# A change to a kernel

A Trainium2 kernel in raw Bass. Each change is traced through the code before it is run; then its result is given, and at the end why.

## The inputs

The reference program's inputs, by name, type and shape:

~~~text
L0_attn_src: float32 [4, 1024, 128]
L0_attn_ln1_g: float32 [128]
L0_attn_ln1_b: float32 [128]
L0_attn_ln2_g: float32 [128]
L0_attn_ln2_b: float32 [128]
L0_attn_W1: float32 [128, 512]
L0_attn_b1: float32 [512]
L0_attn_W2: float32 [512, 128]
L0_attn_b2: float32 [128]
L0_ffn_gate_w: float32 [8, 128]
L0_ffn_w1: float32 [8, 512, 128]
L0_ffn_b1: float32 [8, 512]
L0_ffn_w2: float32 [8, 128, 512]
L0_ffn_b2: float32 [8, 128]
L0_ffn_sw1: float32 [512, 128]
L0_ffn_sb1: float32 [512]
L0_ffn_sw2: float32 [128, 512]
L0_ffn_sb2: float32 [128]
L0_c: float32 [4, 128]
L0_wmod: float32 [128, 768]
~~~

## The kernel

This version passes the check below. Parts that the changes do not touch are left out, as marked.

~~~python
from contextlib import ExitStack
import concourse.bass as bass
from concourse import mybir
F32 = mybir.dt.float32
F16 = mybir.dt.float16
U8 = mybir.dt.uint8
BF16 = mybir.dt.bfloat16
I32 = mybir.dt.int32
ALU = mybir.AluOpType
ACT = mybir.ActivationFunctionType
AX = mybir.AxisListType
P = 128
D = 128
F = 512
B = 4
S = 1024
NT = 32
NU = 8
NX = 9
EPS = 1e-5
BIG = -1e9
TOKS = 256
CAP = NT * P + TOKS
ROW = D + 2
NTL = 2 * NT * P // TOKS + 7
SHARED = NX - 1
NSC = 16
NSTG = 2
NR, NY, NG, NM = 6, 4, 3, 14
NW = (NTL + 7) // 8
FIRST, ALIAS, COUNTS, EXPERTS = -22, 67, 83, 86
LATE = {3: dict(h2_T=57, gate=58, route_a=59, route_x=59, route_b=60, route_p=61, route_c=62, dispatch=62),
# ... lines 33 to 40 left out
SHARED_AT = [67, 68, 71, 73, 74, 75, 76, 77, 78, 79, 80, 81, 82, 83, 84, 85]
def steps(at, period=8, count=NU, late=None, later=0):
    out = {}
    for u in range(count):
        k = LATE[u][late] + later if late in LATE.get(u, ()) else at + period * u
        out.setdefault(k, []).append(u)
    return out
VALUES, MAX_A, MAX_B, MAX_C = (steps(k, 4, 16) for k in (-5, -2, -2, -1))
KEYS = {-15: [0], -14: [1], -13: [2], **{4 * n - 8: [n] for n in range(3, 16)}}
PAIRS = steps(-1, 2, NT)
AHEAD = 6
MASKS, ZEROS = {-17: 0, -14: 1, -12: 2}, {-18: 0, -16: 1, -14: 2}
LN1_A, LN1_N, LN1_B, LN1_C, LN1_D = (
    {k + (8 * u if u > 1 else u): [u] for u in range(NU)} for k in (-22, -19, -18, -16, -15))
RESIDUAL = steps(9)
# ... lines 56 to 58 left out
FF_R, FF_RB = steps(18, late="ff_r"), steps(20, late="ff_rb")
# ... lines 60 to 63 left out
GATE, ROUTE_A, ROUTE_X = steps(35, late="gate"), steps(36, late="route_a"), steps(37, late="route_x")
ROUTE_B, ROUTE_P, ROUTE_C = steps(38, late="route_b"), steps(39, late="route_p"), steps(40, late="route_c")
DISPATCH = [steps(41 + t, late="dispatch", later=t) for t in range(4)]
ATT_A, ATT_B = steps(3, 2, NT), steps(4, 2, NT)
LOAD, SPLIT = steps(-8, 2, 2 + 2 * NX), steps(-6, 2, 2 + 2 * NX)
MODULATE, GATES = steps(-12, 1, B - 1), steps(3, 16, B)
NSH = 2 * NU
NQ = NSH + NTL
TILE = {SHARED_AT[q] if q < NSH else EXPERTS + q - NSH: q for q in range(NQ + 3)}
LAST = max(TILE)
def adaln_block_kernel(nc, src, c_t, wmod, ln1_g, ln1_b, ln2_g, ln2_b, aw1, ab1, aw2, ab2,
                       gate_t, w1_t, b1_t, w2_t, b2_r, out):
    ctx = ExitStack()
    with ctx:
        def sb(name, shape, dt=F32, stack=ctx):
            return stack.enter_context(nc.sbuf_tensor(name, shape, dt))
        def sem(name):
            return ctx.enter_context(nc.semaphore(name))
        V, A, T, G, Y = nc.vector, nc.scalar, nc.tensor, nc.gpsimd, nc.sync
        X = sb("X", [P, NT, D])
        H = sb("H", [P, NT, D])
        MOD = sb("MOD", [P, B, 7, D])
        SA, CA1, GA, SB, CB1, GB, BA = range(7)
# ... lines 87 to 101 left out
        nidx = sb("nidx", [2, 1])
        stg = sb("stg", [P, NSTG, F])
        ident = sb("ident", [P, P])
        id16 = sb("id16", [P, P], F16)
        own = sb("own", [64, 64], F16)
        far = sb("far", [64, P], F16)
        edge = sb("edge", [P, 2, P], BF16)
# ... lines 109 to 113 left out
        PAY = sb("PAY", [P, 2, 4, 2, ROW], I32)
        RT = sb("RT", [P, 2, 4, 5, 8])
        OO = sb("OO", [P, 2, 2, 4, 8])
        MB = sb("MB", [P, 2, 4, 8], BF16)
        gs = sb("gs", [P, 2, 4, 4])
        gs8 = sb("gs8", [P, 2, 8])
        SLF = sb("SLF", [P, 2, 2, 4])
        SL = sb("SL", [P, 2, 2, 4], I32)
        CAR = sb("CAR", [P, 8])
        CARB = sb("CARB", [P, 8], BF16)
        TOK = sb("TOK", [P, NT, 2], I32)
        codes = sb("codes", [P, 8])
        eoff = sb("eoff", [P, 8])
        lower = sb("lower", [P, P], BF16)
        onesb = sb("onesb", [P, P], BF16)
        xh = sb("xh", [P, F], F16)
        xl = sb("xl", [P, F], F16)
        r32 = sb("r32", [P, 2, F])
        rh0 = sb("rh0", [P, 4, F], F16)
        rl0 = sb("rl0", [P, 4, F], F16)
        ps = [ctx.enter_context(nc.psum_tensor(f"ps{i}", [P, 512], F32)) for i in range(8)]
        SM, ST, VO = ps[0:2], ps[2:4], ps[4]
        MISC = [*ps[5:8], VO, *SM, *ST]
        tg = sb("tg", [P, 2, 2, D])
        misc0 = ExitStack()
        ct = sb("ct", [P, 4], F32, misc0)
        sT = sb("sT", [P, 4], F32, misc0)
        sE = sb("sE", [P, 4], F32, misc0)
        sBc = sb("sBc", [P, 4, P], F32, misc0)
# ... lines 143 to 147 left out
        PT = sb("PT", [P, 2, 2, F], F32, att)
        OS = sb("OS", [P, 2, 2, 2, 64], F32, att)
        atile = sb("atile", [P, 2, D], F32, att)
        mx = sb("mx", [P, 2, 4, 8], F32, att)
        nm = sb("nm", [P, 8, 4], F16, att)
        nmT = sb("nmT", [32, 128], F16, att)
        rden = sb("rden", [P, 2, 8, 2], F32, att)
        VW = sb("VW", [P, 2, 2, 2, D], F32, att)
        VP = sb("VP", [P, 2, 2, 8, 48], F32, att)
        hTh = sb("hTh", [P, 2, F], F16, att)
        hTl = sb("hTl", [P, 2, F], F16, att)
        QB = sb("QB", [P, 3, 8, 4, 2, 64], F16, att)
        KS = sb("KS", [P, 3, 2, 8, 256], F16, att)
# ... lines 161 to 165 left out
        tri = sb("tri", [1, 8, 8])
# ... lines 167 to 173 left out
        EID = sb("EID", [1, NW], I32)
# ... lines 175 to 177 left out
        RWI = sb("RWI", [1, 8 * NW], I32)
# ... lines 179 to 181 left out
        PADR = sb("PADR", [P, 2, ROW], I32)
        XM = sb("XM", [P, NTL, 2, 2], I32)
# ... lines 184 to 188 left out
        YB = sb("YB", [P, NT, D])
        keys_d = nc.dram_tensor("scr_keys", (3, 8, 2, 8, B * S), F16, kind="Internal").ap()
        queries_d = nc.dram_tensor("scr_queries", (16, 3, 8, 2, 8, 256), F16, kind="Internal").ap()
        values_d = nc.dram_tensor("scr_values", (B * S, D), F32, kind="Internal").ap()
        rows_d = nc.dram_tensor("scr_rows", (8 * CAP + TOKS, ROW), I32, kind="Internal").ap()
        back_d = nc.dram_tensor("scr_back", (2 * NT * P, D), F32, kind="Internal").ap()
        d_x = [sem(f"d_x{u}") for u in range(NU)]
        d_ct, d_wm, d_rows, d_small = sem("d_ct"), sem("d_wm"), sem("d_rows"), sem("d_small")
        d_stg = [sem(f"d_stg{i}") for i in range(NSTG)]
        d_hT = sem("d_hT")
        d_hq = [sem(f"d_hq{i}") for i in range(2)]
        d_kept = sem("d_kept")
        d_keys = [sem(f"d_keys{i}") for i in range(3)]
        d_values = [sem(f"d_values{i}") for i in range(2)]
        d_max = sem("d_max")
# ... lines 204 to 208 left out
        d_back = [sem(f"d_back{u}") for u in range(NU)]
        c_made = sem("c_made")
        MADE = {name: n + 1 for n, name in enumerate(
            "half id own far onesb edge nidx vp id16 ones lower tok codes gt iota tri padr".split())}
        m_full = [sem(f"m_full{i}") for i in range(8)]
        m_free = [sem(f"m_free{i}") for i in range(8)]
        s_sm, s_st, s_vo = sem("s_sm"), sem("s_st"), sem("s_vo")
        a_sig, a_b2, a_hi, a_split, a_exp, a_vp, a_os, a_pay, a_ex = (
            sem(f"a_{n}") for n in "sig b2 hi split exp vp os pay ex".split())
        a_norm = [sem(f"a_norm{i}") for i in range(4)]
        s_dve = sem("s_dve")
        v_sig, v_silu, v_edge, v_b2, v_own, v_mod, v_gate, v_max, v_nm, v_rest, v_res = (
            sem(f"v_{n}") for n in "sig silu edge b2 own mod gate max nm rest res".split())
        v_lm, v_mb, v_slots, v_car, v_pad, v_eid, v_rwi, v_xT, v_g, v_y, v_out, v_x2 = (
            sem(f"v_{n}") for n in "lm mb slots car pad eid rwi xT g y out x2".split())
        v_seed = [sem(f"v_seed{i}") for i in range(4)]
        v_scaled = [sem(f"v_scaled{i}") for i in range(4)]
        v_shifted = [sem(f"v_shifted{i}") for i in range(4)]
        s_pool = sem("s_pool")
        p_split, p_xb, p_att, p_rest, p_tok, p_zero = (
            sem(f"p_{n}") for n in "split xb att rest tok zero".split())
        p_rstd = [sem(f"p_rstd{i}") for i in range(4)]
        p_shifted = [sem(f"p_shifted{i}") for i in range(4)]
        def sent_back(u, c):
            first = NT * P * c + F * u
            return back_d[first:first + F, :].rearrange("(p t) d -> p t d", t=4)
        def bc(v):
            return v.unsqueeze(1).broadcast_to([P, 4, D])
        def unit(t, u):
            return t[:, 4 * u:4 * u + 4, :]
# ... lines 239 to 243 left out
        def staged(n):
            s = stg[:, n % NSTG, :]
            return s.rearrange("p (j d) -> p j d", d=D) if len(pieces[n][1].shape) == 3 else s
        bank_of = {}
        def bank(*use):
            return MISC[bank_of[use][0]]
        def full(*use):
            i, before = bank_of[use]
            return m_full[i], before + 1
        def freed(*use):
            i, before = bank_of[use]
            return m_free[i], before + 1
        def frees(*use):
            return m_free[bank_of[use][0]]
        def first_half(n):
            return n % 4 == 0
        def last_half(n):
            return n % 4 == 3
        def stored(n):
            return n // 2 + (2 if n % 2 and not last_half(n) else 1)
        def values_landed(n):
            return 16 * sum(3 if first_half(i) or last_half(i) else 2 for i in range(n % 2, n + 1, 2))
        def norm_on_scalar(u):
            return u < NU - 2
        wflat1 = [w[:].rearrange("p e f -> p (e f)").bitcast(U8) for w in (w1h, w1l)]
        w2f = w2c[:].rearrange("p e j h d -> p (e j h d)").bitcast(U8)
        b2f = b2s[:].rearrange("p e d -> p (e d)").bitcast(U8)
        b1f = b1c[:].rearrange("p e j -> p (e j)")
        def turned(u):
            return unit(H, u).rearrange("p t d -> p (t d)").bitcast(F16).rearrange("p (h n) -> p h n", h=2)
        LAG = dict(first=0, rest=1, second=2, send=3)
        def tile_of(step, part):
            q = TILE.get(step, -1) - LAG[part]
            return q if 0 <= q < NQ else None
        def tensor_program():
            ring = [0, 1, 2]
            used = [0] * 8
            def hold(i, use):
                bank_of[use] = i, used[i]
                if used[i]:
                    T.wait_ge(m_free[i], used[i])
                used[i] += 1
                return MISC[i]
            def take(*use):
                ring.append(ring.pop(0))
                return hold(ring[-1], use)
            def fill(ins, *use):
                ins.then_inc(m_full[bank_of[use][0]], 1)
            def window(k):
                n, c = k // 4, k % 4
                return lambda rows, g: KS[0:rows, n % 3, c % 2, g, P * (c // 2):P * (c // 2) + P]
            def queries(k):
                n, c = k // 4, k % 4
                return lambda rows, g: QB[0:rows, n % 3, g, c].rearrange("p h q -> p (h q)")
            def beyond(k):
                return {0: 0, 15: 1}.get(k % 16)
            def scores(k):
                n, c = k // 4, k % 4
                keys, query, v = window(k), queries(k), beyond(k)
                if c == 0:
                    T.wait_ge(d_max, 16 * (n + 1))
                for hf in range(2):
                    if k:
                        T.wait_ge(a_exp, 2 * (k - 1) + hf + 1)
                    if v is not None:
                        T.matmul(ST[hf][:].rearrange("p (g x) -> p g x", x=P), edge[:, v],
                                 onesb[:].unsqueeze(1).broadcast_to([P, 4, P]), start=True, stop=False,
                                 skip_group_check=True)
                    for gg in range(4):
                        t = T.matmul(ST[hf][:, P * gg:P * gg + P], keys(121, 4 * hf + gg), query(121, 4 * hf + gg),
                                     start=v is None, stop=True, skip_group_check=True)
                    t.then_inc(s_st, 1)
            def weigh(k):
                T.wait_ge(a_exp, 2 * k + 2)
                T.wait_ge(a_vp, k // 2 + 1)
                if k:
                    T.wait_ge(a_os, k)
                for r in range(2):
                    for hh in range(2):
                        for j in range(4):
                            t = T.matmul(VO[32 * j:32 * j + 32, 64 * r:64 * r + 64],
                                         VP[:, (k // 2) % 2, k % 2, 4 * r + j, 16 * hh:16 * hh + 32],
                                         PT[:, k % 2, r, P * j + 64 * hh:P * j + 64 * hh + 64],
                                         start=(hh == 0), stop=(hh == 1), tile_position=(0, 32 * j), skip_group_check=True)
                t.then_inc(s_vo, 1)
            def smax(k):
# ... lines 330 to 337 left out
                for hf in range(2):
                    if k:
                        T.wait_ge(v_max, 2 * (k - 1) + hf + 1)
                    if v is not None:
                        T.matmul(SM[hf][:].rearrange("p (g x) -> p g x", x=P), onesb[:],
                                 edge[:, v].unsqueeze(1).broadcast_to([P, 4, P]), start=True, stop=False,
                                 skip_group_check=True)
                    for gg in range(4):
                        t = T.matmul(SM[hf][:, P * gg:P * gg + P], query(120, 4 * hf + gg), keys(120, 4 * hf + gg),
                                     start=v is None, stop=True, skip_group_check=True)
                    t.then_inc(s_sm, 1)
            def transposed(name, u, view):
                bk = take(name, u)
                for j in range(4):
                    t = T.transpose(bk[:, 128 * j:128 * j + 128], view[:, j, :], ident[:])
                fill(t, name, u)
            def layer1(name, u, j, w1, xhi, xlo):
                bk = take(name, u, j)
                cs = slice(128 * j, 128 * j + 128)
                T.matmul(bk[:], w1[0][:, cs], xhi, start=True, stop=False)
                T.matmul(bk[:], w1[0][:, cs], xlo, start=False, stop=False)
                fill(T.matmul(bk[:], w1[1][:, cs], xhi, start=False, stop=True), name, u, j)
            def layer2(name, u, rh, rl, w2, brow):
                bk = take(name, u)
                for t in range(4):
                    o = bk[:, 128 * t:128 * t + 128]
                    for j in range(4):
                        lh = rh[:, j, 128 * t:128 * t + 128]
                        ll = rl[:, j, 128 * t:128 * t + 128]
                        T.matmul(o, lh, w2[0][:, j, :], start=(j == 0), stop=False)
                        T.matmul(o, lh, w2[1][:, j, :], start=False, stop=False)
                        T.matmul(o, ll, w2[0][:, j, :], start=False, stop=False)
                    t = T.matmul(o, ones2[:], b2s[:, brow, :], start=False, stop=True)
                fill(t, name, u)
            def modulate(b):
                for hlf in range(2):
                    bk = take("mod", b, hlf)
                    if b == 0 and hlf == 0:
                        T.wait_ge(v_silu, 1)
                        T.wait_ge(d_wm, 16)
                    fill(T.matmul(bk[:, 0:384], sBc[:, b, :], wm[:, 384 * hlf:384 * hlf + 384], start=True, stop=True),
                         "mod", b, hlf)
            words = {}
            columns = {}
            def first_layer(q, xhi, xlo, weights):
                for half in range(2):
                    bk = hold(4 + 2 * (q % 2) + half, ("first", q, half))
                    for jj in range(2):
                        o = bk[:, TOKS * jj:TOKS * jj + TOKS]
                        wh, wl = weights(2 * half + jj)
                        T.matmul(o, wh, xhi, start=True, stop=False)
                        T.matmul(o, wh, xlo, start=False, stop=False)
                        t = T.matmul(o, wl, xhi, start=False, stop=True)
                    fill(t, "first", q, half)
# ... lines 392 to 404 left out
            def shared_first(q):
                u, cs = q // 2, slice(TOKS * (q % 2), TOKS * (q % 2) + TOKS)
                if q == 0:
                    T.wait_ge(p_split, len(pieces))
                T.wait_ge(*freed("h2T", u))
                first_layer(q, turned(u)[:, 0, cs], turned(u)[:, 1, cs],
                            lambda j: (w1h[:, SHARED, P * j:P * j + P], w1l[:, SHARED, P * j:P * j + P]))
            def shared_second(q):
                second_layer(q, lambda j: (w2c[:, SHARED, j, 0], w2c[:, SHARED, j, 1]), b2s[:, SHARED, :])
            def expert_first(q):
                i = q - NSH
                if i == 0:
                    T.wait_ge(v_eid, 1)
                if i % 8 == 0:
                    words[i // 8] = T.value_load(EID[0:1, i // 8:i // 8 + 1], min_val=0, max_val=2 ** 24 - 1)
                e = columns[i] = T.snap(((words[i // 8] >> 3 * (i % 8)) & 7) * 2 * F)
                T.wait_ge(d_xt[i % NR], 16 * (i // NR + 1))
                first_layer(q, xT[:, i % NR, 0, :], xT[:, i % NR, 1, :],
                            lambda j: [w[:, 256 * j:][:, bass.ds(e, 256)].bitcast(F16) for w in wflat1])
            def expert_second(q):
                e = T.snap(columns.pop(q - NSH) * 2)
                second_layer(q, lambda j: [w2f[:, 4 * D * j + 2 * D * hl:][:, bass.ds(e, 2 * D)].bitcast(F16)
                                           for hl in range(2)], b2f[:, bass.ds(e >> 3, 2 * D)].bitcast(F16))
            for k in range(FIRST, LAST + 1):
# ... lines 429 to 458 left out
                for u in LN1_C.get(k, ()):
                    if u == 0:
                        T.wait_ge(c_made, MADE["id"])
                    T.wait_ge(p_shifted[0], u + 1)
                    transposed("hT", u, unit(H, u))
                for u in X1_T.get(k, ()):
                    if norm_on_scalar(u):
                        T.wait_ge(p_shifted[1], u + 1)
                    else:
                        T.wait_ge(v_shifted[1], u - NU + 3)
                    transposed("x1T", u, unit(H, u))
                for u in FF_1.get(k, ()):
# ... lines 471 to 527 left out
        def scalar_program():
            def high(name, u, hi):
                A.wait_ge(*full(name, u))
                A.activation(hi, bank(name, u)[:], ACT.Copy).then_inc(a_hi, 1)
                hi_count[name, u] = len(hi_count) + 1
            def normalise(ln, slot, u, o, view):
                A.wait_ge(p_rstd[ln], u + 1)
                for i in range(4):
                    z = A.activation(o[:, i, :], view[:, i, :], ACT.Identity, scale=vn[:, slot, i, 1:2],
                                     bias=nmean[:, slot, i:i + 1])
                z.then_inc(a_norm[ln], 1)
            def hidden1(name, u, j, rh, r, func, bias):
                A.wait_ge(*full(name, u, j))
                A.activation(r[:, j % 2, :], bank(name, u, j)[:], func, bias=bias[:, j:j + 1])
                A.activation(rh[:, j, :], bank(name, u, j)[:], func, bias=bias[:, j:j + 1]).then_inc(frees(name, u, j), 1)
            def ff_act(u, j):
                if u and j == 0:
                    A.wait_ge(*full("ff2", u - 1))
                if 4 * u + j >= 2:
                    w = 4 * u + j - 2
                    wu, wj = w // 4, w % 4
                    if wu < 6 and wj % 2:
                        A.wait_ge(p_rest, 2 * wu + wj // 2 + 1)
                    else:
                        A.wait_ge(v_rest, 2 * wu + wj // 2 + 1 if wu < 6 else 12 + 4 * (wu - 6) + wj + 1)
                hidden1("ff1", u, j, rh0, r32, ACT.Relu, ab1c)
# ... lines 554 to 573 left out
            for k in range(FIRST, LAST + 1):
# ... lines 575 to 590 left out
                if k == -21:
                    A.wait_ge(d_ct, 16)
                    A.activation(sE[:], ct[:], ACT.Exp, scale=-1.0).then_inc(a_sig, 1)
                if k == -9:
                    A.wait_ge(d_small, 112)
                    A.activation(b2hi[:], b2row[:], ACT.Copy).then_inc(a_b2, 1)
                for m in PAIRS.get(k, ()):
                    n = m // 2
                    if m == 0:
                        A.wait_ge(c_made, MADE["vp"])
                    A.wait_ge(d_values[n % 2], values_landed(n))
                    if m >= 2:
# ... lines 603 to 658 left out
        def vector_program():
            count = 0
            def did(ins):
                nonlocal count
                count += 1
                ins.then_inc(s_dve, 1)
                return count
            def stats(ln, slot, view):
                for i in range(4):
                    z = V.bn_stats(st6[:, slot, i, :], view[:, i, :])
                V.wait_ge(s_dve, did(z))
                for i in range(4):
                    z = V.bn_aggr(mv[:, slot, i, :], st6[:, slot, i, :])
                V.wait_ge(s_dve, did(z))
                V.tensor_scalar(vn[:, slot, :, 0], mv[:, slot, :, 1], EPS, None, ALU.add).then_inc(v_seed[ln], 1)
            def normalise(ln, slot, u, o, view):
                V.wait_ge(p_rstd[ln], u + 1)
                for i in range(4):
                    z = V.tensor_scalar(o[:, i, :], view[:, i, :], vn[:, slot, i, 1:2], nmean[:, slot, i:i + 1],
                                        ALU.mult, ALU.add)
                normed[ln, u] = did(z)
            def scaled(ln, u, view, scale):
                if (ln, u) in normed:
                    V.wait_ge(s_dve, normed[ln, u])
                else:
                    V.wait_ge(a_norm[ln], u + 1)
                return V.tensor_tensor(view, view, scale, ALU.mult)
            def low(name, u, hi, lo):
                V.wait_ge(a_hi, hi_count[name, u])
                V.tensor_tensor(lo, bank(name, u)[:], hi, ALU.subtract).then_inc(frees(name, u), 1)
            def rest(u, j):
                V.wait_ge(*freed("ff1", u, j))
                V.tensor_tensor(rl0[:, j, :], r32[:, j % 2, :], rh0[:, j, :], ALU.subtract).then_inc(v_rest, 1)
            def tile_rest(q):
                if q >= NG:
                    V.wait_ge(*full("second", q - NG))
                for half in range(2):
                    cs = slice(2 * TOKS * half, 2 * TOKS * half + 2 * TOKS)
                    V.wait_ge(*freed("first", q, half))
                    V.wait_ge(s_dve, did(V.tensor_copy(gh[:, q % NG, cs], g32[:, q % NG, cs])))
                    V.tensor_tensor(gl[:, q % NG, cs], g32[:, q % NG, cs], gh[:, q % NG, cs],
                                    ALU.subtract).then_inc(v_g, 1)
            def tile_send(q):
# ... lines 702 to 704 left out
                if i < 0:
# ... lines 706 to 711 left out
                    V.wait_ge(*freed("second", q))
                    V.tensor_tensor(x, x, tg[:, q % 2], ALU.add).then_inc(v_res, 1)
                else:
                    V.wait_ge(d_xm[i % NM], 16 * (i // NM + 1))
                    if i >= NY:
                        V.wait_ge(d_y[i % NY], 32 * (i // NY))
                    V.tensor_tensor(ysb[:, i % NY], y, XM[:, i, :, 0:1].bitcast(F32).broadcast_to([P, 2, D]),
                                    ALU.mult).then_inc(frees("second", q), 1)
            normed = {}
            wide = [P, 4, 8]
            for k in range(FIRST, LAST + 1):
                if k == ALIAS:
                    V.wait_ge(p_att, NT)
                for n in MAX_A.get(k, ()):
                    V.wait_ge(v_max, 8 * n + 8)
                    if n:
                        V.wait_ge(*full("nm", n - 1))
                    V.tensor_scalar(nm[:], mx[:, n % 2].rearrange("p c g -> p g c"), -1.0, None, ALU.mult).then_inc(v_nm, 1)
                for n in MAX_C.get(k, ()):
                    V.wait_ge(*full("nm", n))
                    if n:
                        V.wait_ge(d_max, 16 * n)
                    V.tensor_copy(nmT[:], bank("nm", n)[0:32, 0:64].bitcast(F16)).then_inc(frees("nm", n), 1)
# ... lines 735 to 757 left out
                    V.tensor_copy(lg, bank("gate", u)[:, 0:32].rearrange("p (t e) -> p t e", e=8)).then_inc(
                        frees("gate", u), 1)
# ... lines 760 to 787 left out
                if k == COUNTS:
# ... lines 789 to 814 left out
                    V.wait_ge(s_dve, did(V.tensor_reduce(sums[:, 1], gj[:], AX.X, ALU.add)))
                    V.wait_ge(s_dve, did(V.scalar_tensor_tensor(sums[:, 1], til[:], float(TOKS), sums[:, 1], ALU.mult,
                                                                ALU.add)))
                    V.tensor_scalar(RWI[:], sums[:, 1], float(8 * CAP), None, ALU.min).then_inc(v_rwi, 1)
                for u in LN1_A.get(k, ()):
                    V.wait_ge(d_x[u], 16)
                    stats(0, u, unit(X, u))
                for u in LN1_B.get(k, ()):
                    b = u // 2
                    V.wait_ge(s_dve, mod_done[b])
                    scaled(0, u, unit(H, u), bc(MOD[:, b, CA1, :])).then_inc(v_scaled[0], 1)
                for u in LN2_A.get(k, ()):
                    V.wait_ge(p_att, 4 * u + 4)
                    stats(1, 8 + u, unit(H, u))
                for u in LN2_B.get(k, ()):
                    z = scaled(1, u, unit(H, u), bc(rows[:, 0, :]))
                    if norm_on_scalar(u):
                        z.then_inc(v_scaled[1], 1)
                    else:
                        V.wait_ge(s_dve, did(z))
# ... lines 835 to 885 left out
                for b in GATES.get(k, ()):
# ... lines 887 to 889 left out
                    V.tensor_scalar(tg[:, 0], g, 0.0, 2.0, ALU.is_ge, ALU.mult)
                    V.wait_ge(s_dve, did(V.scalar_tensor_tensor(tg[:, 1], g, -1.0, g, ALU.mult, ALU.max)))
                    V.wait_ge(s_dve, did(V.tensor_scalar(tg[:, 1], tg[:, 1], 0.25, None, ALU.max)))
                    V.wait_ge(s_dve, did(V.scalar_tensor_tensor(g, tg[:, 0], -1.0, tg[:, 1], ALU.add, ALU.mult)))
                    V.tensor_tensor(MOD[:, b, BA, :], MOD[:, b, GA, :], rows[:, 3, :], ALU.mult)
                    V.tensor_tensor(MOD[:, b, GA, :], MOD[:, b, GA, :], rows[:, 2, :], ALU.mult).then_inc(v_gate, 1)
                    V.wait_ge(v_gate, b + 1)
                if k == -21:
                    V.wait_ge(a_sig, 1)
                    V.wait_ge(s_dve, did(V.tensor_scalar(sE[:], sE[:], 1.0, None, ALU.add)))
                    V.wait_ge(s_dve, did(V.reciprocal(sE[:], sE[:])))
                    V.wait_ge(s_dve, did(V.tensor_tensor(sT[:], ct[:], sE[:], ALU.mult)))
                    V.tensor_copy(sBc[:], sT[:].unsqueeze(2).broadcast_to([P, 4, P])).then_inc(v_silu, 1)
                if k == -9:
                    V.wait_ge(a_b2, 1)
                    V.wait_ge(c_made, MADE["nidx"])
                    V.wait_ge(s_dve, did(V.memset(b2s[:], 0.0)))
                    V.scalar_tensor_tensor(b2s[0:2], b2hi[:], nidx[:], b2row[:], ALU.mult, ALU.add).then_inc(v_b2, 1)
                    V.wait_ge(v_b2, 1)
                    V.memset(VW[0:32, 0, 0, 0], 0.0)
                    V.memset(VW[96:P, 1, 1, 1], 0.0).then_inc(v_edge, 1)
                if k in MASKS:
                    i = MASKS[k]
                    if i == 0:
                        V.wait_ge(c_made, MADE["own"])
                        V.wait_ge(c_made, MADE["far"])
                    V.wait_ge(p_zero, i + 1)
                    V.tensor_copy(QB[0:64, i].rearrange("p g c h q -> p (g c h) q"),
                                  own[:].unsqueeze(1).broadcast_to([64, 64, 64]))
                    V.tensor_copy(KS[0:64, i].rearrange("p a g (w x) -> p (a g w) x", x=P),
                                  far[:].unsqueeze(1).broadcast_to([64, 32, P])).then_inc(v_own, 1)
                if k == 4:
                    V.memset(CAR[:], 0.0)
# ... lines 923 to 941 left out
                q = tile_of(k, "rest")
# ... lines 943 to 953 left out
        def gpsimd_program():
            count = 0
            def did(ins):
                nonlocal count
                count += 1
                ins.then_inc(s_pool, 1)
                return count
            def select(tile, cond, fill, base_, pattern, cm):
                return G.affine_select(out=tile, in_=tile, compare_op=cond, fill=fill, base=base_, pattern=pattern,
                                       channel_multiplier=cm)
            def zeros_then(t, value=0.0):
                G.wait_ge(s_pool, did(G.memset(t, value)))
            def diag(t, base_=0):
                return select(t, ALU.not_equal, 1.0, base_, [[-1, t.shape[-1]]], 1)
            def rstd(ln, slot, u):
                y = vn[:, slot, :, 1]
                G.wait_ge(v_seed[ln], u + 1)
                minus = did(G.tensor_scalar(nmean[:, slot], mv[:, slot, :, 0], -1.0, None, ALU.mult))
                G.wait_ge(c_made, MADE["half"])
                z = did(G.tensor_tensor(y, vn[:, slot, :, 0], mhalf[:], ALU.pow))
                G.wait_ge(s_pool, max(minus, z))
                G.tensor_tensor(nmean[:, slot], nmean[:, slot], y, ALU.mult).then_inc(p_rstd[ln], 1)
            def rest(u, j):
                G.wait_ge(*freed("ff1", u, j))
                G.tensor_tensor(rl0[:, j, :], r32[:, j % 2, :], rh0[:, j, :], ALU.subtract).then_inc(p_rest, 1)
            G.memset(mhalf[:], -0.5).then_inc(c_made, 1)
            zeros_then(ident[:])
            diag(ident[:]).then_inc(c_made, 1)
            zeros_then(own[:])
            select(own[:], ALU.not_equal, 32768.0, 0, [[-1, 64]], 1).then_inc(c_made, 1)
            zeros_then(far[:])
            G.wait_ge(s_pool, did(select(far[:], ALU.is_ge, -32768.0, 0, [[1, P]], -1)))
            select(far[:], ALU.is_ge, -32768.0, 64, [[-1, P]], 1).then_inc(c_made, 1)
            G.memset(onesb[:], 1.0).then_inc(c_made, 1)
            zeros_then(edge[:])
            G.memset(edge[0:1, 0, 0:32], BIG)
            G.memset(edge[0:1, 1, 96:P], BIG).then_inc(c_made, 1)
            G.iota(nidx[:], pattern=[[0, 1]], base=0, channel_multiplier=-1,
                   allow_small_or_imprecise_dtypes=True).then_inc(c_made, 1)
            for k in range(FIRST, LAST + 1):
                if k == ALIAS:
                    G.wait_ge(p_att, NT)
                for u in FF_R.get(k, ()):
# ... lines 997 to 1003 left out
                for t in ATT_B.get(k, ()):
                    if t % 4 == 0:
                        G.wait_ge(d_kept, 16 * (t // 4 + 1))
                    G.wait_ge(*freed("att", t))
                    G.tensor_tensor(H[:, t, :], H[:, t, :], atile[:, t % 2, :], ALU.add).then_inc(p_att, 1)
                for u in LN1_A.get(k, ()):
                    rstd(0, u, u)
                for u in LN1_B.get(k, ()):
                    G.wait_ge(v_scaled[0], u + 1)
                    G.tensor_tensor(unit(H, u), unit(H, u), bc(MOD[:, u // 2, SA, :]), ALU.add).then_inc(p_shifted[0], 1)
                for u in RESIDUAL.get(k, ()):
                    G.wait_ge(v_gate, u // 2 + 1)
                    G.tensor_tensor(unit(X, u), unit(X, u), bc(MOD[:, u // 2, BA, :]), ALU.add).then_inc(p_xb, 1)
                for u in LN2_A.get(k, ()):
                    rstd(1, 8 + u, u)
                for u in LN2_B.get(k, ()):
                    if norm_on_scalar(u):
                        G.wait_ge(v_scaled[1], u + 1)
                        G.tensor_tensor(unit(H, u), unit(H, u), bc(rows[:, 1, :]), ALU.add).then_inc(p_shifted[1], 1)
                for u in LN4_A.get(k, ()):
# ... lines 1024 to 1028 left out
                for t in range(4):
                    for u in DISPATCH[t].get(k, ()):
# ... lines 1031 to 1034 left out
                        for c in range(2):
                            G.indirect_dma_start(
                                rows_d, bass.IndirectOffsetOnAxis(ap=SL[:, u % 2, c, t:t + 1], axis=0),
                                PAY[:, u % 2, t, c, :], None).then_inc(d_sent[u % 2], 16)
                for n in SPLIT.get(k, ()):
                    G.wait_ge(a_split, n + 1)
                    G.tensor_tensor(pieces[n][2], staged(n), pieces[n][1], ALU.subtract).then_inc(p_split, 1)
                if k in ZEROS:
                    i = ZEROS[k]
                    G.memset(QB[:, i], 0.0)
                    G.memset(KS[:, i].bitcast(I32), 0x3C003C00).then_inc(p_zero, 1)
                if k == -12:
                    zeros_then(VP[:])
                    G.memset(VP[:].rearrange("p s w i (a x) -> p (s w i) a x", a=3)[:, :, 0:3:2, 8:9], 1.0).then_inc(c_made, 1)
                if k == -11:
                    zeros_then(id16[:])
                    diag(id16[:]).then_inc(c_made, 1)
                if k == 4:
                    zeros_then(ones2[:])
# ... lines 1054 to 1092 left out
        def sync_program():
            def fetch(i):
                if i >= NR:
                    Y.wait_ge(*full("first", NSH + i - NR, 1))
                r = Y.value_load(RWI[0:1, i:i + 1], min_val=0, max_val=8 * CAP)
                Y.dma_start_transpose(xT[:, i % NR], rows_d[bass.ds(r, TOKS), 0:D].bitcast(F16)).then_inc(d_xt[i % NR], 16)
                Y.dma_start(XM[:, i], rows_d[bass.ds(r, TOKS), D:D + 2].rearrange("(c p) w -> p c w", p=P)).then_inc(
                    d_xm[i % NM], 16)
# ... lines 1101 to 1111 left out
            Y.dma_start(b1c[:], b1_t.rearrange("p (e j) -> p e j", j=4)).then_inc(d_small, 16)
            for i, v in enumerate((ln1_g, ln1_b)):
                Y.dma_start(rows[:, i, :], v.rearrange("(a n) -> a n", a=1).broadcast_to([P, D])).then_inc(d_small, 16)
            for k in range(FIRST, LAST + 1):
                if k == ALIAS:
                    Y.wait_ge(p_att, NT)
                for n in MAX_C.get(k, ()):
                    Y.wait_ge(*freed("nm", n))
                    Y.dma_start(QB[120:121, n % 3].rearrange("p g c h q -> p (g c) (h q)"), nmT[:]).then_inc(d_max, 16)
                for u in LN1_D.get(k, ()):
                    if u:
                        Y.wait_ge(d_hT, 48 * u)
                        for i in range(2):
                            Y.wait_ge(d_hq[i], 48 * u)
                        Y.wait_ge(d_kept, 16 * u)
                    Y.wait_ge(*freed("hT", u))
                    hi, lo = hTh[:, u % 2, :], hTl[:, u % 2, :]
                    for i, part in enumerate((lo, hi, hi)):
                        Y.dma_start(keys_d[i, :, :, :, F * u:F * u + F].rearrange("d h g x -> (h g) d x"), part).then_inc(
                            d_hT, 16)
                    for n in (2 * u, 2 * u + 1):
                        for i, part in enumerate((hi, hi, lo)):
                            Y.dma_start(queries_d[n, i].rearrange("d h g x -> (h g) d x"),
                                        part[:, 256 * (n % 2):256 * (n % 2) + 256]).then_inc(d_hq[n % 2], 16)
                    Y.wait_ge(p_shifted[0], u + 1)
                    Y.dma_start(values_d[F * u:F * u + F, :].rearrange("(t p) d -> p t d", p=P), unit(H, u)).then_inc(d_kept, 16)
                for n in KEYS.get(k, ()):
                    if n < 3:
                        Y.wait_ge(p_zero, n + 1)
                    else:
                        Y.wait_ge(s_st, 8 * (n - 2))
                    Y.wait_ge(d_hT, 48 * stored(n))
                    Y.wait_ge(d_hq[n % 2], 48 * (n // 2 + 1))
                    for h in range(2):
                        rows_ = slice(64 + 32 * h, 88 + 32 * h)
                        Y.dma_start(QB[rows_, n % 3, :, :, h].rearrange("p g c q -> p (g c) q"),
                                    queries_d[n, :, :, h].rearrange("s d g (c q) -> (s d) (g c) q", q=64)
                                    ).then_inc(d_keys[n % 3], 16)
                        keys = keys_d[:, :, h].rearrange("s d g x -> (s d) g x")
                        for par in range(2):
                            x = 256 * n - 32 + 64 * par
                            lo = 32 if first_half(n) and par == 0 else 0
                            hi = 224 if last_half(n) and par == 1 else 256
                            Y.dma_start(KS[rows_, n % 3, par, :, lo:hi], keys[:, :, x + lo:x + hi]).then_inc(d_keys[n % 3], 16)
                for n in VALUES.get(k, ()):
                    if n < 2:
# ... lines 1158 to 1200 left out
        hi_count = {}
# ... lines 1202 to 1207 left out
_ORDER = ["src", "c_t", "wmod", "ln1_g", "ln1_b", "ln2_g", "ln2_b", "aw1", "ab1", "aw2", "ab2",
          "gate_t", "w1_t", "b1_t", "w2_t", "b2_r"]
def kernel(**inputs):
# ... lines 1211 to 1217 left out
    b2 = np.concatenate([i["L0_ffn_b2"], i["L0_ffn_sb2"][None]])
# ... lines 1219 to 1231 left out
    for name in _ORDER:
        a = np.ascontiguousarray(laid[name])
        arrays[f"in_{name}"] = a
        args.append(nc.dram_tensor(f"in_{name}", a.shape, mybir.dt.from_np(a.dtype), kind="ExternalInput").ap())
    o = nc.dram_tensor("out_0", (4, 1024, 128), mybir.dt.float32, kind="ExternalOutput").ap()
# ... lines 1237 to 1240 left out
~~~

## The check

Each version is built for the chip and then run in the instruction-level simulator with its race detector on. The run must end, and the outputs must be finite and agree with the reference within bounds. A version can fail by a data race, a semaphore race, a deadlock, NaN or inf, wrong values, a read of memory that it has not written, or a refusal by the build. The simulator fills memory that was never written with NaN and refuses most reads of bytes that still belong to an earlier tile.

## Change 1, to the kernel above

~~~diff
--- before.py
+++ after.py
@@ -49,7 +49,7 @@
 KEYS = {-15: [0], -14: [1], -13: [2], **{4 * n - 8: [n] for n in range(3, 16)}}
 PAIRS = steps(-1, 2, NT)
 AHEAD = 6
-MASKS, ZEROS = {-17: 0, -14: 1, -12: 2}, {-18: 0, -16: 1, -14: 2}
+MASKS = {-14: 0, -11: 1, -1: 2}
 LN1_A, LN1_N, LN1_B, LN1_C, LN1_D = (
     {k + (8 * u if u > 1 else u): [u] for u in range(NU)} for k in (-22, -19, -18, -16, -15))
 RESIDUAL = steps(9)
@@ -66,7 +66,7 @@
 DISPATCH = [steps(41 + t, late="dispatch", later=t) for t in range(4)]
 ATT_A, ATT_B = steps(3, 2, NT), steps(4, 2, NT)
 LOAD, SPLIT = steps(-8, 2, 2 + 2 * NX), steps(-6, 2, 2 + 2 * NX)
-MODULATE, GATES = steps(-12, 1, B - 1), steps(3, 16, B)
+MODULATE, GATES = {-12: [0], -1: [1, 2]}, steps(3, 16, B)
 NSH = 2 * NU
 NQ = NSH + NTL
 TILE = {SHARED_AT[q] if q < NSH else EXPERTS + q - NSH: q for q in range(NQ + 3)}
@@ -126,6 +126,7 @@
         eoff = sb("eoff", [P, 8])
         lower = sb("lower", [P, P], BF16)
         onesb = sb("onesb", [P, P], BF16)
+        onesr = sb("onesr", [32, P], F16)
         xh = sb("xh", [P, F], F16)
         xl = sb("xl", [P, F], F16)
         r32 = sb("r32", [P, 2, F])
@@ -197,7 +198,7 @@
         d_stg = [sem(f"d_stg{i}") for i in range(NSTG)]
         d_hT = sem("d_hT")
         d_hq = [sem(f"d_hq{i}") for i in range(2)]
-        d_kept = sem("d_kept")
+        d_kept, d_ones = sem("d_kept"), sem("d_ones")
         d_keys = [sem(f"d_keys{i}") for i in range(3)]
         d_values = [sem(f"d_values{i}") for i in range(2)]
         d_max = sem("d_max")
@@ -209,7 +210,7 @@
         d_back = [sem(f"d_back{u}") for u in range(NU)]
         c_made = sem("c_made")
         MADE = {name: n + 1 for n, name in enumerate(
-            "half id own far onesb edge nidx vp id16 ones lower tok codes gt iota tri padr".split())}
+            "half onesr id own far onesb edge nidx vp id16 ones lower tok codes gt iota tri padr".split())}
         m_full = [sem(f"m_full{i}") for i in range(8)]
         m_free = [sem(f"m_free{i}") for i in range(8)]
         s_sm, s_st, s_vo = sem("s_sm"), sem("s_st"), sem("s_vo")
@@ -217,8 +218,8 @@
             sem(f"a_{n}") for n in "sig b2 hi split exp vp os pay ex".split())
         a_norm = [sem(f"a_norm{i}") for i in range(4)]
         s_dve = sem("s_dve")
-        v_sig, v_silu, v_edge, v_b2, v_own, v_mod, v_gate, v_max, v_nm, v_rest, v_res = (
-            sem(f"v_{n}") for n in "sig silu edge b2 own mod gate max nm rest res".split())
+        v_sig, v_silu, v_edge, v_b2, v_zero, v_own, v_mod, v_gate, v_max, v_nm, v_rest, v_res = (
+            sem(f"v_{n}") for n in "sig silu edge b2 zero own mod gate max nm rest res".split())
         v_lm, v_mb, v_slots, v_car, v_pad, v_eid, v_rwi, v_xT, v_g, v_y, v_out, v_x2 = (
             sem(f"v_{n}") for n in "lm mb slots car pad eid rwi xT g y out x2".split())
         v_seed = [sem(f"v_seed{i}") for i in range(4)]
@@ -263,6 +264,8 @@
             return n // 2 + (2 if n % 2 and not last_half(n) else 1)
         def values_landed(n):
             return 16 * sum(3 if first_half(i) or last_half(i) else 2 for i in range(n % 2, n + 1, 2))
+        def shifted(u):
+            return (v_shifted[0], u + 1) if u < 2 else (p_shifted[0], u - 1)
         def norm_on_scalar(u):
             return u < NU - 2
         wflat1 = [w[:].rearrange("p e f -> p (e f)").bitcast(U8) for w in (w1h, w1l)]
@@ -300,6 +303,8 @@
             def scores(k):
                 n, c = k // 4, k % 4
                 keys, query, v = window(k), queries(k), beyond(k)
+                if k == 0:
+                    T.wait_ge(d_ones, 48)
                 if c == 0:
                     T.wait_ge(d_max, 16 * (n + 1))
                 for hf in range(2):
@@ -459,7 +464,7 @@
                 for u in LN1_C.get(k, ()):
                     if u == 0:
                         T.wait_ge(c_made, MADE["id"])
-                    T.wait_ge(p_shifted[0], u + 1)
+                    T.wait_ge(*shifted(u))
                     transposed("hT", u, unit(H, u))
                 for u in X1_T.get(k, ()):
                     if norm_on_scalar(u):
@@ -591,7 +596,7 @@
                 if k == -21:
                     A.wait_ge(d_ct, 16)
                     A.activation(sE[:], ct[:], ACT.Exp, scale=-1.0).then_inc(a_sig, 1)
-                if k == -9:
+                if k == -13:
                     A.wait_ge(d_small, 112)
                     A.activation(b2hi[:], b2row[:], ACT.Copy).then_inc(a_b2, 1)
                 for m in PAIRS.get(k, ()):
@@ -719,6 +724,13 @@
                                     ALU.mult).then_inc(frees("second", q), 1)
             normed = {}
             wide = [P, 4, 8]
+            for i in range(2):
+                V.memset(QB[64:P, i], 0.0).then_inc(v_zero, 1)
+            V.wait_ge(a_sig, 1)
+            V.wait_ge(s_dve, did(V.tensor_scalar(sE[:], sE[:], 1.0, None, ALU.add)))
+            V.wait_ge(s_dve, did(V.reciprocal(sE[:], sE[:])))
+            V.wait_ge(s_dve, did(V.tensor_tensor(sT[:], ct[:], sE[:], ALU.mult)))
+            V.tensor_copy(sBc[:], sT[:].unsqueeze(2).broadcast_to([P, 4, P])).then_inc(v_silu, 1)
             for k in range(FIRST, LAST + 1):
                 if k == ALIAS:
                     V.wait_ge(p_att, NT)
@@ -822,7 +834,12 @@
                 for u in LN1_B.get(k, ()):
                     b = u // 2
                     V.wait_ge(s_dve, mod_done[b])
-                    scaled(0, u, unit(H, u), bc(MOD[:, b, CA1, :])).then_inc(v_scaled[0], 1)
+                    z = scaled(0, u, unit(H, u), bc(MOD[:, b, CA1, :]))
+                    if u >= 2:
+                        z.then_inc(v_scaled[0], 1)
+                    else:
+                        V.wait_ge(s_dve, did(z))
+                        V.tensor_tensor(unit(H, u), unit(H, u), bc(MOD[:, b, SA, :]), ALU.add).then_inc(v_shifted[0], 1)
                 for u in LN2_A.get(k, ()):
                     V.wait_ge(p_att, 4 * u + 4)
                     stats(1, 8 + u, unit(H, u))
@@ -894,13 +911,7 @@
                     V.tensor_tensor(MOD[:, b, BA, :], MOD[:, b, GA, :], rows[:, 3, :], ALU.mult)
                     V.tensor_tensor(MOD[:, b, GA, :], MOD[:, b, GA, :], rows[:, 2, :], ALU.mult).then_inc(v_gate, 1)
                     V.wait_ge(v_gate, b + 1)
-                if k == -21:
-                    V.wait_ge(a_sig, 1)
-                    V.wait_ge(s_dve, did(V.tensor_scalar(sE[:], sE[:], 1.0, None, ALU.add)))
-                    V.wait_ge(s_dve, did(V.reciprocal(sE[:], sE[:])))
-                    V.wait_ge(s_dve, did(V.tensor_tensor(sT[:], ct[:], sE[:], ALU.mult)))
-                    V.tensor_copy(sBc[:], sT[:].unsqueeze(2).broadcast_to([P, 4, P])).then_inc(v_silu, 1)
-                if k == -9:
+                if k == -13:
                     V.wait_ge(a_b2, 1)
                     V.wait_ge(c_made, MADE["nidx"])
                     V.wait_ge(s_dve, did(V.memset(b2s[:], 0.0)))
@@ -913,7 +924,8 @@
                     if i == 0:
                         V.wait_ge(c_made, MADE["own"])
                         V.wait_ge(c_made, MADE["far"])
-                    V.wait_ge(p_zero, i + 1)
+                    if i == 2:
+                        V.wait_ge(p_zero, 1)
                     V.tensor_copy(QB[0:64, i].rearrange("p g c h q -> p (g c h) q"),
                                   own[:].unsqueeze(1).broadcast_to([64, 64, 64]))
                     V.tensor_copy(KS[0:64, i].rearrange("p a g (w x) -> p (a g w) x", x=P),
@@ -977,6 +989,7 @@
                 G.wait_ge(*freed("ff1", u, j))
                 G.tensor_tensor(rl0[:, j, :], r32[:, j % 2, :], rh0[:, j, :], ALU.subtract).then_inc(p_rest, 1)
             G.memset(mhalf[:], -0.5).then_inc(c_made, 1)
+            G.memset(onesr[:], 1.0).then_inc(c_made, 1)
             zeros_then(ident[:])
             diag(ident[:]).then_inc(c_made, 1)
             zeros_then(own[:])
@@ -990,6 +1003,7 @@
             G.memset(edge[0:1, 1, 96:P], BIG).then_inc(c_made, 1)
             G.iota(nidx[:], pattern=[[0, 1]], base=0, channel_multiplier=-1,
                    allow_small_or_imprecise_dtypes=True).then_inc(c_made, 1)
+            G.memset(QB[:, 2].bitcast(I32), 0).then_inc(p_zero, 1)
             for k in range(FIRST, LAST + 1):
                 if k == ALIAS:
                     G.wait_ge(p_att, NT)
@@ -1009,7 +1023,9 @@
                 for u in LN1_A.get(k, ()):
                     rstd(0, u, u)
                 for u in LN1_B.get(k, ()):
-                    G.wait_ge(v_scaled[0], u + 1)
+                    if u < 2:
+                        continue
+                    G.wait_ge(v_scaled[0], u - 1)
                     G.tensor_tensor(unit(H, u), unit(H, u), bc(MOD[:, u // 2, SA, :]), ALU.add).then_inc(p_shifted[0], 1)
                 for u in RESIDUAL.get(k, ()):
                     G.wait_ge(v_gate, u // 2 + 1)
@@ -1039,10 +1055,6 @@
                 for n in SPLIT.get(k, ()):
                     G.wait_ge(a_split, n + 1)
                     G.tensor_tensor(pieces[n][2], staged(n), pieces[n][1], ALU.subtract).then_inc(p_split, 1)
-                if k in ZEROS:
-                    i = ZEROS[k]
-                    G.memset(QB[:, i], 0.0)
-                    G.memset(KS[:, i].bitcast(I32), 0x3C003C00).then_inc(p_zero, 1)
                 if k == -12:
                     zeros_then(VP[:])
                     G.memset(VP[:].rearrange("p s w i (a x) -> p (s w i) a x", a=3)[:, :, 0:3:2, 8:9], 1.0).then_inc(c_made, 1)
@@ -1112,6 +1124,9 @@
             Y.dma_start(b1c[:], b1_t.rearrange("p (e j) -> p e j", j=4)).then_inc(d_small, 16)
             for i, v in enumerate((ln1_g, ln1_b)):
                 Y.dma_start(rows[:, i, :], v.rearrange("(a n) -> a n", a=1).broadcast_to([P, D])).then_inc(d_small, 16)
+            Y.wait_ge(c_made, MADE["onesr"])
+            for i in range(3):
+                Y.dma_start(KS[120:121, i].rearrange("p a g (w x) -> p (a g w) x", x=P), onesr[:]).then_inc(d_ones, 16)
             for k in range(FIRST, LAST + 1):
                 if k == ALIAS:
                     Y.wait_ge(p_att, NT)
@@ -1124,20 +1139,25 @@
                         for i in range(2):
                             Y.wait_ge(d_hq[i], 48 * u)
                         Y.wait_ge(d_kept, 16 * u)
-                    Y.wait_ge(*freed("hT", u))
-                    hi, lo = hTh[:, u % 2, :], hTl[:, u % 2, :]
-                    for i, part in enumerate((lo, hi, hi)):
-                        Y.dma_start(keys_d[i, :, :, :, F * u:F * u + F].rearrange("d h g x -> (h g) d x"), part).then_inc(
-                            d_hT, 16)
-                    for n in (2 * u, 2 * u + 1):
-                        for i, part in enumerate((hi, hi, lo)):
-                            Y.dma_start(queries_d[n, i].rearrange("d h g x -> (h g) d x"),
-                                        part[:, 256 * (n % 2):256 * (n % 2) + 256]).then_inc(d_hq[n % 2], 16)
-                    Y.wait_ge(p_shifted[0], u + 1)
+                    for part, copies in ((hTh[:, u % 2, :], [(1, 0), (2, 1)]), (hTl[:, u % 2, :], [(0, 2)])):
+                        if len(copies) == 2:
+                            Y.wait_ge(a_hi, hi_count["hT", u])
+                        else:
+                            Y.wait_ge(*freed("hT", u))
+                        for i, _ in copies:
+                            Y.dma_start(keys_d[i, :, :, :, F * u:F * u + F].rearrange("d h g x -> (h g) d x"),
+                                        part).then_inc(d_hT, 16)
+                        for n in (2 * u, 2 * u + 1):
+                            for _, i in copies:
+                                Y.dma_start(queries_d[n, i].rearrange("d h g x -> (h g) d x"),
+                                            part[:, 256 * (n % 2):256 * (n % 2) + 256]).then_inc(d_hq[n % 2], 16)
+                    Y.wait_ge(*shifted(u))
                     Y.dma_start(values_d[F * u:F * u + F, :].rearrange("(t p) d -> p t d", p=P), unit(H, u)).then_inc(d_kept, 16)
                 for n in KEYS.get(k, ()):
-                    if n < 3:
-                        Y.wait_ge(p_zero, n + 1)
+                    if n < 2:
+                        Y.wait_ge(v_zero, n + 1)
+                    elif n == 2:
+                        Y.wait_ge(p_zero, 1)
                     else:
                         Y.wait_ge(s_st, 8 * (n - 2))
                     Y.wait_ge(d_hT, 48 * stored(n))
~~~

### Trace

1. Hunks in order.
- `MASKS` moves to steps -14, -11, -1; `ZEROS` is dropped.
- `MODULATE` becomes {-12: [0], -1: [1, 2]}.
- New tile `onesr` [32, 128] fp16; new semaphores `d_ones`, `v_zero`; `MADE` gains "onesr" at count 2, later names shift by one.
- `shifted(u)`: `v_shifted[0]` for u < 2, otherwise `p_shifted[0]` at u - 1.
- `scores(0)` waits `d_ones` >= 48; `LN1_C` waits `shifted(u)`.
- The ScalarE `b2hi` block moves from step -9 to -13.
- VectorE zeroes `QB[64:P, 0]` and `QB[64:P, 1]`, then runs the silu chain, before its loop.
- VectorE adds the `SA` shift itself for u = 0, 1.
- The VectorE `b2s`/`VW` block moves to -13; the mask block waits `p_zero` only for i = 2.
- GpSimd fills `onesr`, zeroes `QB[:, 2]`, skips u < 2 in `LN1_B`, and loses the `ZEROS` block, including `G.memset(KS[:, i].bitcast(I32), 0x3C003C00)`.
- SyncE copies `onesr` into `KS[120:121, i]`, splits the `hT` stores into high and low parts, and waits `v_zero` or `p_zero` in `KEYS`.

2. What the removed `ZEROS` block wrote. It zeroed all 128 partitions of `QB[:, i]` and filled all 128 partitions of `KS[:, i]` with fp16 1.0. Its `p_zero` increments gated the mask copies and the first three key loads. Each tile needs a new count of its writers.

3. `QB` writers. Slots 0 and 1: partitions 64..127 from the VectorE memsets, 0..63 from the `own` copy, which covers 8·4·2 = 64 blocks of 64. Slot 2: the GpSimd memset covers everything. The query DMAs write rows 64..87 (h = 0) and 96..119 (h = 1); row 120 comes from `nmT`. Every partition 0..120 has a writer.

4. `KS` writers after the change.
- Rows 0..63: `V.tensor_copy(KS[0:64, i]..., far...)`, 2·8·2 = 32 blocks of 128, the full slot.
- Rows 64..87 and 96..119: `rows_ = slice(64 + 32 * h, 88 + 32 * h)`, columns `lo:hi`.
- Row 120: the `onesr` DMA; 32 × 128 = 4096 elements matches 2·8·256.
- Rows 88..95 and 121..127: no printed line writes them.

5. `KS` readers. `window(k)` returns `KS[0:rows, n % 3, c % 2, g, ...]`. `smax` calls `keys(120, 4 * hf + gg)` as the moving operand; `scores` calls `keys(121, ...)` as the stationary one. Both ranges start at 0 and include rows 88..95. For `smax(0)`: n = 0, c = 0, the operand is `KS[0:120, 0, 0, g, 0:128]`. Does anything put data in rows 88..95 first? The only full-partition write was the removed memset. The key DMA stops at 88 and resumes at 96. These eight partitions are read unwritten in all three slots, on every schedule.

6. A second hole in the same first matmul. For n = 0, `first_half(0)` holds, so with par = 0 the DMA has `lo = 32`. Columns 0..31 of rows 64..87 and 96..119 in `KS[:, 0, 0]` are skipped, and `smax(0)` reads columns 0..127. The memset used to leave 1.0 there; the `edge` matmul with `BIG` then masked those columns. Slot 0 next meets `last_half` at n = 3, par = 1, `hi = 224`, but n = 0 already wrote columns 224..255 of par 1. That later case is covered; n = 0 is not.

7. Effect. The simulator fills unwritten memory with NaN. The matching `QB` rows 88..95 are zero, and 0 × NaN is NaN, so every element of `SM[0]` and `SM[1]` would be NaN, then `mx`, `nm` and the scores. Adding -1e9 from `edge` does not remove a NaN. The cause is a read of never-written SBUF. The head of `smax` (lines 330 to 337) is left out, as is the allocation of the `att` stack; no conclusion rests on them.

8. `MADE` counts. GpSimd increments `c_made` in the order `mhalf` 1, `onesr` 2, `ident` 3, `own` 4, `far` 5, `onesb` 6, `edge` 7, `nidx` 8, `VP` 9, `id16` 10. This matches "half onesr id own far onesb edge nidx vp id16". `Y.wait_ge(c_made, MADE["onesr"])` precedes the three DMAs; 3 × 16 = 48 equals the wait in `scores(0)`. `smax` reads only rows 0..119 and does not touch row 120.

9. `shifted` counts. `LN1_B` falls at -18 (u = 0), -17 (u = 1), -2 (u = 2), up to 38 (u = 7). VectorE raises `v_shifted[0]` to 1 and 2 after `V.wait_ge(s_dve, did(z))`. For u = 2, `v_scaled[0]` becomes 1 and GpSimd waits u - 1 = 1, then `p_shifted[0]` = 1 = `shifted(2)`. For u = 7 both are 6. TensorE and SyncE use the same function, so producer and consumer counts agree.

10. `MODULATE`. `mod_done[b]` is needed at `LN1_B`: b = 1 for u = 2 at step -2, while the dictionary puts batches 1 and 2 at key -1. How the dictionary index maps to a batch is decided in left-out lines: the old `steps(-12, 1, B - 1)` gives three entries for four batches, and u = 0 already needs `mod_done[0]` at -18, before -12. That points to an offset of one, under which key -12 serves batch 1 in time for -2, and key -1 serves batches 2 and 3 for steps 14 and 30. The lines are not printed, so this stays unconfirmed.

11. Silu chain before the loop. VectorE waits `a_sig`, which ScalarE raises at step -21 after `d_ct`. If ScalarE had a step -22 action waiting on VectorE loop work, a cycle would form; `LN1_N` begins at -19, after -21, so the printed schedule gives none.

12. Mask order. Slot 0 is masked at -14, rows 0..63, disjoint from the key DMA rows and from the memset of rows 64..127. `KEYS` n = 0, 1 wait `v_zero` 1, 2, one increment per memset. Slot 2's copy at -1 waits `p_zero` 1 and n = 2's DMA does too. The consumer wait on `v_own` lies in left-out lines.

13. Split `hT` stores. The high part waits `a_hi` at `hi_count["hT", u]`, raised by the ScalarE copy into `hTh`; the low part waits `freed("hT", u)`, raised by the subtract. Keys get hi at 1, 2 and lo at 0; queries hi at 0, 1 and lo at 2, as before. `d_hT` gains 48 per u and each `d_hq` 48, so the waits `48 * u` hold.

14. Weighing. The counts in steps 8, 9, 12 and 13 close. The unwritten `KS` rows 88..95, with columns 0..31 of slot 0, are read by the first `smax` matmul on every schedule. The forecast is a read of memory never written, with NaN in `SM` as the form it would take if reported later.

Verdict before the run: it reads memory that it has not written, or goes out of bounds (chance of passing: 3 in 100).

### Result

The version read memory that it had not written, or went out of bounds.

~~~text
RuntimeError: Attempt to read data for sbuf tensor KS (id: 77) accessed memory that's partially uninitialized
~~~

## Trying a fix

Steps 5 and 6 found this fault. KS in the message is the operand of `smax`: rows 88..95 of all three slots have no writer, and columns 0..31 of slot 0's par 0 in the key rows have none before `smax(0)`. Filling rows 64..127 before the ones and key DMAs covers both.

~~~diff
--- before.py
+++ after.py
@@ -726,4 +726,5 @@
             wide = [P, 4, 8]
             for i in range(2):
+                V.memset(KS[64:P, i], 1.0)
                 V.memset(QB[64:P, i], 0.0).then_inc(v_zero, 1)
             V.wait_ge(a_sig, 1)
@@ -1004,4 +1005,5 @@
             G.iota(nidx[:], pattern=[[0, 1]], base=0, channel_multiplier=-1,
                    allow_small_or_imprecise_dtypes=True).then_inc(c_made, 1)
+            G.memset(KS[64:P, 2].bitcast(I32), 0x3C003C00)
             G.memset(QB[:, 2].bitcast(I32), 0).then_inc(p_zero, 1)
             for k in range(FIRST, LAST + 1):
@@ -1126,4 +1128,6 @@
                 Y.dma_start(rows[:, i, :], v.rearrange("(a n) -> a n", a=1).broadcast_to([P, D])).then_inc(d_small, 16)
             Y.wait_ge(c_made, MADE["onesr"])
+            Y.wait_ge(v_zero, 2)
+            Y.wait_ge(p_zero, 1)
             for i in range(3):
                 Y.dma_start(KS[120:121, i].rearrange("p a g (w x) -> p (a g w) x", x=P), onesr[:]).then_inc(d_ones, 16)
~~~

Rows 0..63 keep the `far` copy and rows 64..127 now start finite in every slot. The existing counts, two on `v_zero` and one on `p_zero`, follow the fills, so the ones and key DMAs land after them. Neither producer waits on SyncE before its increment, so no cycle appears. The remaining risk is a later fault that the NaN read hid, above all in the moved modulation or in the left-out waits. Chance of passing: 80 in 100.

The patched version failed with a data race.

~~~text
RaceCondition: Serialization hazard (Pool instruction with Q7 core 0 writing SBUF partitions 64-79 then Pool instruction with Q7 core 4 writing SBUF partitions 64-79): the earlier instruction is Pool instruction #20 and engine Pool is only synchronized with Pool instructions through #16 when the current instruction issues; two Q7 cores both reading, or both writing, the same 16 SBUF partitions at the same time can corrupt data and hang the Pool engine (seen on trn2 hardware). Make the Pool engine wait for the earlier instruction's completion before it issues the current one.
Earlier instruction:
I-12946 :  PL Memset out=[dt.int32@KS_set+397312:[[6144, 64], [1, 2048]]] mode=Const constant=1006648320 
Current instruction:
I-12947 :  PL Memset out=[dt.int32@QB_set+4096:[[6144, 128], [1, 2048]]] mode=Const constant=0  update:S[p_zero]++1
~~~

### A second try, on top of the first

The run never reached a verdict on the first cause; its patch fell short by adding a Pool hazard. I-12946 is the new `G.memset(KS[64:P, 2]...)` and I-12947 the `QB[:, 2]` memset. Cores count from the start partition, so core 0 writes 64-79 in the first, and core 4, counted from partition 0, in the second. The last wait before them follows the `edge` fill, so nothing orders the pair; `p_zero` rises only after the second. The `KS` fill itself follows a wait that covers the full-height `onesb` and `edge` fills, and the two later `edge` writes and `nidx` stay inside partitions 0-15. A repair can finish the `KS` fill before the `QB` one. `zeros_then` supplies exactly that through `s_pool`. The VectorE fills of slots 0 and 1 use no Q7 cores.

~~~diff
--- before.py
+++ after.py
@@ -1005,5 +1005,5 @@
             G.iota(nidx[:], pattern=[[0, 1]], base=0, channel_multiplier=-1,
                    allow_small_or_imprecise_dtypes=True).then_inc(c_made, 1)
-            G.memset(KS[64:P, 2].bitcast(I32), 0x3C003C00)
+            zeros_then(KS[64:P, 2].bitcast(I32), 0x3C003C00)
             G.memset(QB[:, 2].bitcast(I32), 0).then_inc(p_zero, 1)
             for k in range(FIRST, LAST + 1):
~~~

The wait puts completion of the `KS` fill on all cores before the `QB` fill issues, which closes the reported pair. `did` raises the `s_pool` count with the increment, so later waits on returned counts stay exact, and Pool waits only on itself, so no deadlock follows. What weighs against it is a fault hidden so far in the moved schedule or in left-out lines. Chance of passing: 83 in 100.

The patched version passed the check.

The last run confirms that the finite fills and the ordered Pool pair pass; it was not run on a chip. The patch cures the fault. It gives up part of the change: `KS` rows 64..127 are filled again, so the `onesr` DMAs rewrite ones, and all three wait for both fills, though slots 0 and 1 need only `v_zero`. In the first try, "the NaN read" is false: the simulator refused the read.

## Why change 1 failed

For a plain matmul such as those in `smax`, the simulator refuses an operand of which any byte was never written, whatever the other operand holds. In the passing kernel `G.memset(KS[:, i].bitcast(I32), 0x3C003C00)` protected these reads.

The second fault had its own rule: two Pool instructions in which different Q7 cores both write, or both read, the same 16 partitions need a completion wait or an explicit drain between them. The Trainium skill's page "GPSIMD Engine Reference" states that consecutive Pool instructions are not a barrier between the cores.

On a chip (not run) the matmul would take stale bytes. Rows 88..95 meet zeroed `QB` rows, harmless only if those bytes decode as finite fp16; the skipped columns meet real queries, shielded only by the `BIG` mask.

The trace in hindsight. Steps 5 and 6 decided it. Step 7 is false as a description of the run: "every element of `SM[0]` and `SM[1]` would be NaN"; the simulator refused the read of `KS` outright, before any NaN product. Step 10 rested on a guessed batch offset in left-out lines, and step 12 left the `v_own` wait unseen; the patched version alters neither, so both doubts are settled for the simulator. So is the cycle question of step 11, with two more SyncE waits added. The Pool pair of the first try lay outside the trace, since the first patch created it.

To carry over. When a change replaces a whole-tile fill by narrower writers, list the partitions and columns each remaining writer covers, trimmed edge loads included, and compare the union with the full range that any instruction reads. When a repair adds a Pool compute instruction, compare its operands' start partitions with those of its unwaited neighbours; where the starts differ and the partitions overlap, check which Q7 core serves each shared group of 16.
